# A change to a kernel

A Trainium2 kernel in raw Bass. Each change is traced through the code before it is run; then its result is given, and at the end why.

## The inputs

The reference program's inputs, by name, type and shape:

~~~text
x: float32 [2, 2048, 512]
ctx_1024: float32 [2, 128, 512]
mask_Bx1x1xS2_ik0: int32 [2, 1, 1, 128]
L0_xattn_W_out: float32 [512, 512]
L0_ffn_proj_w: float32 [6, 512]
L0_ffn_anchors: float32 [6, 6]
L0_ffn_routing_temp: float32 []
L0_ffn_w1: float32 [6, 512, 256]
L0_ffn_w2: float32 [6, 256, 512]
~~~

## The kernel

This version passes the check below. Parts that the changes do not touch are left out, as marked.

~~~python
from contextlib import ExitStack
import concourse.bass as bass
from concourse import mybir
ALU = mybir.AluOpType
ACT = mybir.ActivationFunctionType
AX = mybir.AxisListType
F32 = mybir.dt.float32
F32R = mybir.dt.float32r
U32 = mybir.dt.uint32
I32 = mybir.dt.int32
P = 128
HEADS, HD = 16, 32
EXPERTS, HID = 6, 256
# ... lines 14 to 16 left out
def xattn_moe(nc, x, ctx_in, mask, w_out, proj_w, anchors, routing_temp, w1, w2, out):
    batches, seq, emb = x.shape
    keys = ctx_in.shape[1]
    kchunks = emb // P
    hpg = P // HD
    blk = 4 * P
    nblk = batches * seq // blk
    ntile = nblk * 4
    blk_per_batch = seq // blk
    scale = float(emb) ** -0.5
    halves = HID // P
    btiles = seq // P
    region = seq
    NT = (2 * seq + EXPERTS * (P - 1)) // P
# ... lines 31 to 34 left out
    rows = (EXPERTS - 1) * region + NT * P
# ... lines 36 to 41 left out
    R_BIAS = 3 * HD
    R_MAX = R_BIAS + 2
# ... lines 44 to 53 left out
    perm_d = dram("perm_d", [batches * rows, 1], I32)
# ... lines 55 to 58 left out
    with ctx:
        ctx.enter_context(nc.allow_non_contiguous_dma(reason="one mask value to a partition"))
        base = -(-nc.sbuf_base // 64) * 64
# ... lines 62 to 71 left out
        ident = sb("ident", [P, P])
        vals = sb("vals", [P, batches * kchunks, P])
        ones = sb("ones", [P, HD])
        fold = sb("fold", [P, EXPERTS])
        projT = sb("projT", [P, kchunks, HD])
        anc = sb("anc", [P, EXPERTS, 6])
        tri = sb("tri", [P, EXPERTS, EXPERTS])
        earlier = sb("earlier", [P, P])
        allones = sb("allones", [P, P])
        steps = sb("steps", [P, btiles])
        tileno = sb("tileno", [P, NT])
        expno = sb("expno", [P, EXPERTS])
        rank01 = sb("rank01", [P, 2])
        before = sb("before", [P, 5, 4])
        token = sb("token", [P, blk_per_batch, 4])
        used = sb("used", [P, batches, blk_per_batch + 1, EXPERTS])
# ... lines 88 to 92 left out
        temp = sb("temp", [P, 1])
        tclip = sb("tclip", [P, 1])
        tinv = sb("tinv", [P, 1])
# ... lines 96 to 128 left out
        woH = sb("woH", [P, kchunks, emb], F32R)
        woL = sb("woL", [P, kchunks, emb], F32R)
# ... lines 131 to 164 left out
        maski = sb("maski", [P, batches, 1], I32)
# ... lines 166 to 169 left out
        pjraw = sb("pjraw", [EXPERTS, emb])
        zeros = sb("zeros", [P, batches * rows // P])
        cursor[0] = att_end
        ctok = sb("ctok", [P, batches, emb])
        kmask = sb("kmask", [P, batches, emb])
        ktok = sb("ktok", [P, batches, HEADS, P])
        woraw = sb("woraw", [P, kchunks, emb])
        assert cursor[0] <= mid_base
        cursor[0] = mid_base
        kss = sb("kss", [P, batches * kchunks, 6 * keys], F32R)
# ... lines 180 to 214 left out
        yg = sb("yg", [P, TAIL, 2, emb])
        x2c = sb("x2c", [P, CPI, emb])
        x2t = sb("x2t", [P, btiles, emb])
# ... lines 218 to 223 stand in the diff
        def sem(name):
# ... lines 225 to 231 stand in the diff
        s_kT, s_kss, s_vals, s_gap = sem("s_kT"), sem("s_kss"), sem("s_vals"), sem("s_gap")
        s_woT, s_woH, s_woL = sem("s_woT"), sem("s_woH"), sem("s_woL")
        s_pjT, s_pj = sem("s_pjT"), sem("s_pj")
        s_pool, s_dve, s_sync = sem("s_pool"), sem("s_dve"), sem("s_sync")
        x_in = sems("x_in", 4)
        st_done, mv_done = sem("st_done"), sem("mv_done")
        rstd_done, nmr_done = sem("rstd_done"), sem("nmr_done")
        xhi_done, xn_done, xlo_done = sem("xhi_done"), sem("xn_done"), sem("xlo_done")
        th_ready, tl_ready = sem("th_ready"), sem("tl_ready")
        qth_done, qtl_done = sem("qth_done"), sem("qtl_done")
        q_out = sems("q_out", 4)
        q_in = sems("q_in", 4)
        mx_ready, mx_done = sem("mx_ready"), sem("mx_done")
        nmh_done, nml_done = sem("nmh_done"), sem("nml_done")
        mt_ready, mt_done = sem("mt_ready"), sem("mt_done")
        m_in = sems("m_in", 4)
        sc_ready, exp_done = sem("sc_ready"), sem("exp_done")
        pv_done, sums_ready, den_done, rec_done, newton_done, at_done = (
            sem("pv_done"), sem("sums_ready"), sem("den_done"), sem("rec_done"), sem("newton_done"), sem("at_done"))
        at_out = sems("at_out", 4)
        att_in = sems("att_in", 4)
        xr_in, atH_done, atL_done = sem("xr_in"), sem("atH_done"), sem("atL_done")
        wo_done, out_ready, add_done = sem("wo_done"), sem("out_ready"), sem("add_done")
        st2_done, mv2_done, rs2_done, xn2_done = sem("st2_done"), sem("mv2_done"), sem("rs2_done"), sem("xn2_done")
        nmr2_done, zp_ready, zp_done = sem("nmr2_done"), sem("zp_ready"), sem("zp_done")
        t2_ready, t2_done = sem("t2_ready"), sem("t2_done")
        x2_out, xn_out = sem("x2_out"), sem("xn_out")
        z_ready, q_done, rt, rw, ldif_done, lexp_done, w_done = (
            sem("z_ready"), sem("q_done"), sem("rt"), sem("rw"), sem("ldif_done"), sem("lexp_done"), sem("w_done"))
        sel_done, pl, pl_ready, used_done, place_done, share_done, token_done, scattered = (
            sem("sel_done"), sem("pl"), sem("pl_ready"), sem("used_done"), sem("place_done"), sem("share_done"),
            sem("token_done"), sem("scattered"))
        s_zero, perm_zero, s_pos, tb, tab_done = sem("s_zero"), sem("perm_zero"), sem("s_pos"), sem("tb"), sem("tab_done")
        wr_in, wH_done, wL_done = sem("wr_in"), sem("wH_done"), sem("wL_done")
        s_pe = sem("s_pe")
        pidx_in, xg_in = sems("pidx_in", 4), sems("xg_in", 4)
        xt_ready, xh_done, xl_done = sem("xt_ready"), sem("xh_done"), sem("xl_done")
        up_ready, gel_done, ht_ready, hh_done, hl_done = (
            sem("up_ready"), sem("gel_done"), sem("ht_ready"), sem("hh_done"), sem("hl_done"))
        y_ready, yc_done, y_out = sem("y_ready"), sem("yc_done"), sems("y_out", 2)
        sidx_done, yg_in = sems("sidx_done", TAIL), sems("yg_in", TAIL)
        x2c_in, x2t_in = sems("x2c_in", CPI), sem("x2t_in")
        half_done, cmb_done, o_out, o2_out = sems("half_done", TAIL), sems("cmb_done", TAIL), sems("o_out", CPI), sem("o2_out")
        block = ctx.enter_context(nc.Block())
        def after(eng, semaphore, count):
            if not isinstance(count, int) or count > 0:
                eng.wait_ge(semaphore, count)
        def apart(eng, tick):
            eng.sem_inc(tick, 1)
        def live(v, n):
            return not isinstance(v, int) or 0 <= v < n
        def at(i, s, lag):
            return 4 * batches * i + (s - lag), batches * i + (s - lag) // 4, (s - lag) % 4
        def batch_of(s, lag):
            return (s - lag) // 4 % batches
        def block_of(i, s, lag):
            return batch_of(s, lag) * blk_per_batch + i + (s - lag) // (4 * batches)
# ... lines 289 to 300 stand in the diff
                iteration(i)
        def middle_loop(eng, body):
            for i in range(3):
                body(i)
            with eng.Fori(3, blk_per_batch + 2) as i:
                body(i)
            for i in range(blk_per_batch + 2, nblk + 3):
# ... lines 308 to 319 left out
        def expert_loop(eng, body):
# ... lines 321 to 328 left out
            with eng.Fori(C0 + 2, tiles // TPI - 1) as i:
# ... lines 330 to 332 left out
        combined = [btiles // CPI if k < CPI else 0 for k in range(TAIL)]
        def combine_loop(eng, body):
            body(0)
# ... lines 336 to 353 stand in the diff
                        sp.wait_ge(at_out[g], 16 * nblk)
                if live(i, nblk):
# ... lines 356 to 358 left out
            def step(i, s):
                w, n, t = at(i, s, 0)
                if live(w, ntile):
                    after(sp, xhi_done, w - 3)
                    after(sp, xn_done, w - 3)
                    sp.dma_start(xin[:, t, :], x_t[block_of(i, s, 0), t, :, :]).then_inc(x_in[t], 16)
                m, n, g = at(i, s, L_MT + SP_AHEAD)
                if live(m, ntile):
                    sp.wait_ge(mt_done, m + 1)
                    sp.dma_start(qst[R_MAX:R_MAX + 2, g, :, :].bitcast(F32), mhl[:, g % 2, :]).then_inc(m_in[g], 16)
                v, n, g = at(i, s, L_STORE + SP_AHEAD)
                if live(v, ntile):
                    sp.wait_ge(at_done, v + 1)
                    sp.dma_start(att_d[block_of(i, s, L_STORE + SP_AHEAD), g, :, :], atT[:, g % 2, :]).then_inc(at_out[g], 16)
                u, n, g = at(i, s, L_UNIT + SP_AHEAD)
                if live(u, ntile):
                    if isinstance(u, int) and u == 0:
                        sp.wait_ge(s_row1, 1)
                    for k in range(4):
                        sp.wait_ge(q_out[k], 32 * (n + 1))
                    apart(sp, s_sync)
                    after(sp, sc_ready, hpg * (u - 3))
                    q3 = qhi_d[n, g, :, :].rearrange("(h r) t -> r h t", r=HD)
                    sp.dma_start(qst[0:HD, g, :, :].bitcast(F32), q3).then_inc(q_in[g], 16)
                    sp.dma_start(qst[2 * HD:3 * HD, g, :, :].bitcast(F32), q3).then_inc(q_in[g], 16)
                    sp.dma_start(qst[HD:2 * HD, g, :, :].bitcast(F32),
                                 qlo_d[n, g, :, :].rearrange("(h r) t -> r h t", r=HD)).then_inc(q_in[g], 16)
                if isinstance(i, int) and (i, s) == (blk_per_batch + 1, 0):
                    for g in range(4):
                        sp.wait_ge(at_out[g], 16)
                    load_attention(0, range(4))
                    sp.dma_start(xres[:], x_t[0, :, :, :].rearrange("t p d -> p t d")).then_inc(xr_in, 16)
                w, n, t = at(i, s, L_TR + SP_AHEAD)
                if live(w, ntile):
                    sp.wait_ge(qth_done, w + 1)
                    sp.dma_start(qhi_d[n, :, :, t * P:(t + 1) * P].rearrange("k p t -> p k t"), qth[:, t % 2, :, :])\
                      .then_inc(q_out[t], 16)
# ... lines 396 to 402 stand in the diff
                if live(n, nblk):
                    sp.wait_ge(xn2_done, 4 * n + 4)
# ... lines 405 to 422 left out
            sp.wait_ge(perm_zero, 16)
            middle_loop(sp, middle)
            sp.wait_ge(xn_out, 16 * blk_per_batch)
            sp.wait_ge(scattered, 16 * 8 * blk_per_batch)
# ... lines 427 to 431 left out
            def load_tokens(row, p, n):
                after(sp, xg_in[p], 16 * n)
                apart(sp, s_sync)
                sp.dma_start(pidx[:, p, :].bitcast(I32), perm_d[bass.ds(row, P), :]).then_inc(pidx_in[p], 16)
# ... lines 436 to 438 left out
            def experts(i, combine=True):
# ... lines 440 to 447 left out
                for k in range(TPI):
# ... lines 449 to 459 left out
                    if not combine and k % 2:
                        c = 2 * (i - LEAD) + k // 2
                        sp.dma_start(x2t[:, at1(c), :].squeeze(1), x2_rows[btiles + c, :, :]).then_inc(x2t_in, 16)
# ... lines 463 to 472 left out
            def put_together(j):
                for k in range(TAIL):
                    if live(j - 1, btiles // TAIL):
                        c = TAIL * (j - 1) + k
                        sp.wait_ge(cmb_done[k], combined[k] + j)
                        sp.dma_start(out_rows[btiles + c, :, :], x2t[:, at1(c), :].squeeze(1)).then_inc(o2_out, 16)
            combine_loop(sp, put_together)
            for q in range(CPI):
                sp.wait_ge(o_out[q], 16 * (btiles // CPI))
            sp.wait_ge(o2_out, 16 * btiles)
        @block.gpsimd
        def _(pool):
            nc.gpsimd.memset(ident[:], 0.0).then_inc(s_ident, 1)
# ... lines 486 to 534 stand in the diff
                    pool.wait_ge(mv_done, w + 1)
                    after(pool, xhi_done, w - 3)
                    apart(pool, s_pool)
                    nc.gpsimd.tensor_scalar(vare1[:, t, :], mv1[:, t, 1:2], LN_EPS, None, ALU.add).then_inc(rstd_done, 1)
                    pool.wait_ge(rstd_done, 2 * w + 1)
                    nc.gpsimd.tensor_tensor(rstd1[:, t, :], vare1[:, t, :], nhalf[:, 0, :], ALU.pow).then_inc(rstd_done, 1)
                    pool.wait_ge(rstd_done, 2 * w + 2)
                    apart(pool, s_pool)
                    nc.gpsimd.tensor_scalar(nmr1[:, t, :], mv1[:, t, 0:1], rstd1[:, t, :], -1.0, ALU.mult, ALU.mult)\
                      .then_inc(nmr_done, 1)
                v, n, g = at(i, s, L_MAX)
                if live(v, ntile):
                    pool.wait_ge(mx_done, 4 * v + 4)
                    after(pool, mt_ready, v - 1)
                    apart(pool, s_pool)
                    nc.gpsimd.tensor_scalar(nmhl[:, g % 2, :, 0:hpg].bitcast(F32R), nmax[:, g % 2, :, :], 1.0, None,
                                            ALU.mult).then_inc(nmh_done, 1)
                    pool.wait_ge(nmh_done, v + 1)
                    nc.gpsimd.tensor_tensor(nmhl[:, g % 2, :, hpg:2 * hpg].bitcast(F32R), nmax[:, g % 2, :, :],
                                            nmhl[:, g % 2, :, 0:hpg], ALU.subtract).then_inc(nml_done, 1)
                w, n, t = at(i, s, L_NORM)
                if live(w, ntile):
                    pool.wait_ge(xn_done, w + 1)
                    pool.wait_ge(xhi_done, w + 1)
# ... lines 559 to 565 stand in the diff
                    pool.wait_ge(pidx_in[p], 16 * (n + 1))
                    after(pool, xt_ready, w - 3)
                    apart(pool, s_pool)
                    b = w // NT if isinstance(w, int) else int(combine)
                    nc.gpsimd.indirect_dma_start(xg[:, p, :], None, xn_d[b],
                                                 bass.IndirectOffsetOnAxis(ap=pidx[:, p, :], axis=0)).then_inc(xg_in[p], 16)
            def middle(i):
# ... lines 573 to 589 left out
                if live(n, nblk):
# ... lines 591 to 593 left out
                    if isinstance(n, int) and n == 0:
                        pool.wait_ge(perm_zero, 16)
# ... lines 596 to 601 left out
                if not isinstance(i, int) or 2 <= i <= EXPERTS + 1:
# ... lines 603 to 605 left out
                    nc.gpsimd.tensor_tensor(w1L[:, e, :, :], wraw[:, 0, :].rearrange("p (k h) -> p k h", k=kchunks),
                                            w1H[:, e, :, :], ALU.subtract).then_inc(wL_done, 1)
                    pool.wait_ge(wH_done, 2 * e + 2)
                    apart(pool, s_pool)
                    nc.gpsimd.tensor_tensor(w2L[:, e, :, :], wraw[:, 1, :].rearrange("p (j d) -> p j d", j=halves),
                                            w2H[:, e, :, :], ALU.subtract).then_inc(wL_done, 1)
# ... lines 612 to 621 left out
            def experts(i, combine=True):
                for k in range(TPI):
# ... lines 624 to 626 left out
                    if combine and k in (0, TPI - 1) and live(j, btiles // CPI):
                        if isinstance(j, int) and j == 0 and q == 0:
                            for p in range(2):
                                pool.wait_ge(y_out[p], 16 * (NT // 2))
# ... lines 631 to 634 left out
            def put_together(j):
                for k in range(TAIL):
                    if live(j, btiles // TAIL):
                        fetch_outputs(1, (k, combined[k] + j))
# ... lines 639 to 655 stand in the diff
                    after(act, pv_done, v - 1)
                    nc.scalar.activation(prob[:, g % 2, h, :], ps[:, B_SC + h % 2, :], ACT.Exp, scale=scale)\
                      .then_inc(exp_done, 1)
            def step(i, s):
                v, n, g = at(i, s, L_SC)
                if live(v, ntile):
                    exps(v, g, (0, 1))
                m, mn, mg = at(i, s, L_MT)
                if live(m, ntile):
                    _, pn, pg = at(i, s, L_MT + 2)
                    act.wait_ge(mt_ready, m + 1)
                    after(act, m_in[pg], 16 * (pn + 1))
                    nc.scalar.activation(mhl[:, mg % 2, :], ps[0:2 * hpg, B_TL, :], ACT.Copy).then_inc(mt_done, 1)
                if live(v, ntile):
                    exps(v, g, (2, 3))
                f, fn, ft = at(i, s, L_NORM)
                if live(f, ntile):
                    act.wait_ge(nmr_done, f + 1)
                    act.wait_ge(x_in[ft], 16 * (fn + 1))
                    after(act, th_ready, f - 1)
                    after(act, xlo_done, f - 1)
                    nc.scalar.activation(xhi[:, ft % 2, :].bitcast(F32R), xin[:, ft, :], ACT.Identity,
                                         bias=nmr1[:, ft, :], scale=rstd1[:, ft, :]).then_inc(xhi_done, 1)
                w, wn, wt = at(i, s, L_TR)
                if live(w, ntile):
                    _, pn, pt = at(i, s, L_TR + 2)
                    act.wait_ge(th_ready, w + 1)
                    after(act, q_out[pt], 32 * (pn + 1))
                    nc.scalar.activation(qth[:, wt % 2, :, :], ps[:, B_TH, :].rearrange("p (k t) -> p k t", k=kchunks),
                                         ACT.Copy).then_inc(qth_done, 1)
                    act.wait_ge(tl_ready, w + 1)
                    nc.scalar.activation(qtl[:, wt % 2, :, :], ps[:, B_TL, :].rearrange("p (k t) -> p k t", k=kchunks),
                                         ACT.Copy).then_inc(qtl_done, 1)
                d, dn, dg = at(i, s, L_PV)
                if live(d, ntile):
                    act.wait_ge(sums_ready, d + 1)
                    after(act, rec_done, d)
                    nc.scalar.activation(lnden[:], ps[:, B_DEN, :], ACT.Ln).then_inc(den_done, 1)
# ... lines 694 to 701 stand in the diff
                    if g < 3:
                        after(act, wo_done, 3 * (i - 1) + g + 1)
                    else:
                        after(act, out_ready, 4 * i)
                    nc.scalar.activation(atH[:, g, :], attf[:, g, :], ACT.Copy).then_inc(atH_done, 1)
# ... lines 707 to 720 left out
            def middle(i):
                n = i - 2
                if live(n, nblk):
                    act.wait_ge(zp_ready, n + 1)
                    after(act, z_ready, n)
                    nc.scalar.activation(zpart[:], ps[:, B_ZP, :], ACT.Copy).then_inc(zp_done, 1)
# ... lines 727 to 755 left out
            def experts(i, combine=True):
                for k in range(TPI):
                    w, p, n = tl(i, k, L_T)
                    if live(w, tiles):
                        act.wait_ge(xt_ready, w + 1)
                        after(act, up_ready, w - 1)
                        nc.scalar.activation(xgH[:, p, :, :], ps[:, B_X + p, :].rearrange("p (k t) -> p k t", k=kchunks),
                                             ACT.Copy).then_inc(xh_done, 1)
# ... lines 764 to 769 left out
                    if live(w, tiles):
                        act.wait_ge(ht_ready, w + 1)
                        after(act, y_ready, w - 1)
                        nc.scalar.activation(hH[:, p, :, :], ps[:, B_H + p, 0:HID].rearrange("p (j t) -> p j t", j=halves),
                                             ACT.Copy).then_inc(hh_done, 1)
# ... lines 775 to 781 stand in the diff
                ins.then_inc(s_set, 1)
                dve.wait_ge(s_set, chain[0])
            link(nc.vector.tensor_scalar(m01[:], maski[:], 0.0, None, ALU.not_equal))
# ... lines 785 to 792 stand in the diff
                link(nc.vector.tensor_copy(ktok[:, b, :, 0:HD].bitcast(F32R), km))
                nc.vector.tensor_tensor(ktok[:, b, :, 2 * HD:3 * HD].bitcast(F32R), km, ktok[:, b, :, 0:HD], ALU.subtract)\
                  .then_inc(s_ktok, 1)
                nc.vector.tensor_copy(ktok[:, b, :, R_BIAS:R_BIAS + 1], bhi[:, b, :].unsqueeze(1).to_broadcast([P, HEADS, 1]))\
# ... lines 797 to 808 stand in the diff
                    after(dve, nml_done, v - 1)
                    nc.vector.tensor_reduce(nmax[:, g % 2, t, :],
                                            ps[:, B_MX + t % 2, :].rearrange("p (h k) -> p h k", h=hpg),
                                            axis=AX.X, op=ALU.max, negate=True).then_inc(mx_done, 1)
            def step(i, s):
                d, dn, dg = at(i, s, L_DIV)
                v, n, g = at(i, s, L_MAX)
                if live(d, ntile):
                    dve.wait_ge(rec_done, d + 1)
                    after(dve, at_done, d)
                    nc.vector.tensor_tensor(newton[:], ps[:, B_DEN, :], rden[:, dg % 2, :], ALU.mult).then_inc(newton_done, 1)
                    dve.wait_ge(newton_done, 2 * d + 1)
                    nc.vector.scalar_tensor_tensor(newton[:], newton[:], 2.0, rden[:, dg % 2, :], ALU.subtract, ALU.mult)\
                      .then_inc(newton_done, 1)
                if live(v, ntile):
                    maxima(v, g, (0,))
                if live(d, ntile):
                    _, pn, pg = at(i, s, L_DIV + 2)
                    dve.wait_ge(newton_done, 2 * d + 2)
                    dve.wait_ge(pv_done, d + 1)
                    after(dve, at_out[pg], 16 * (pn + 1))
                    nc.vector.scalar_tensor_tensor(atT[:, dg % 2, :], ps[:, B_NUM, :], -1.0, newton[:], ALU.mult, ALU.mult)\
                      .then_inc(at_done, 1)
                if live(v, ntile):
                    maxima(v, g, (1,))
                w, wn, t = at(i, s, L_STAT)
                if live(w, ntile):
                    dve.wait_ge(x_in[t], 16 * (wn + 1))
                    after(dve, mv_done, w - 3)
                    nc.vector.bn_stats(st1[:, t, :], xin[:, t, :]).then_inc(st_done, 1)
                f, fn, ft = at(i, s, L_NORM)
                if live(f, ntile):
                    dve.wait_ge(rstd_done, 2 * f + 2)
                    after(dve, xlo_done, f - 1)
                    nc.vector.tensor_scalar(xn[:, ft % 2, :], xin[:, ft, :], mv1[:, ft, 0:1], rstd1[:, ft, :],
                                            ALU.subtract, ALU.mult).then_inc(xn_done, 1)
                if live(w, ntile):
                    dve.wait_ge(st_done, w + 1)
                    after(dve, xn_done, w - 3)
                    apart(dve, s_dve)
# ... lines 849 to 855 stand in the diff
                    ins.then_inc(rt, 1)
                    dve.wait_ge(rt, RT * n + k)
                dve.wait_ge(q_done, n + 1)
                after(dve, share_done, n)
                link(nc.vector.tensor_tensor(qa[:], qr[:].unsqueeze(2).to_broadcast([P, 4, EXPERTS, 6]),
                                             anc[:].unsqueeze(1).to_broadcast([P, 4, EXPERTS, 6]), ALU.mult), 1)
                link(nc.vector.tensor_reduce(dot[:], qa[:], axis=AX.X, op=ALU.add), 2)
                link(nc.vector.tensor_scalar(dot[:], dot[:], 6.0, 0.5, ALU.subtract, ALU.mult), 3)
# ... lines 864 to 866 left out
                nc.vector.tensor_tensor(ldif[:], lgs[:], lmax[:].unsqueeze(2).to_broadcast([P, 4, EXPERTS]),
                                        ALU.subtract).then_inc(ldif_done, 1)
                mine = lgs[:].unsqueeze(3).to_broadcast([P, 4, EXPERTS, EXPERTS])
                other = lgs[:].unsqueeze(2).to_broadcast([P, 4, EXPERTS, EXPERTS])
                nc.vector.tensor_tensor(gt[:], other, mine, ALU.is_gt).then_inc(rt, 1)
# ... lines 872 to 877 left out
                def link(ins, k):
                    ins.then_inc(rw, 1)
                    dve.wait_ge(rw, RW * n + k)
# ... lines 881 to 899 left out
            def places(n):
# ... lines 901 to 906 left out
                nc.vector.tensor_tensor(used[:, b, at1(m + 1), :],
                                        ps[:, B_Z, PL0 + 4 * EXPERTS:PL0 + 5 * EXPERTS].unsqueeze(1),
                                        used[:, b, at1(m), :], ALU.add).then_inc(used_done, 1)
# ... lines 910 to 915 left out
                nc.vector.tensor_scalar(place_now[:, last, :, :], slot01[:], 0.0, float(batches * rows - 1), ALU.max, ALU.min).then_inc(place_done, 1)
                apart(dve, s_dve)
                nc.vector.tensor_copy(token_now[:, last, :], token[:, at1(m), :].squeeze(1)).then_inc(token_done, 1)
# ... lines 919 to 927 left out
            def split(i, g):
                if live(i, nblk):
                    dve.wait_ge(atH_done, 4 * i + g + 1)
                    nc.vector.tensor_tensor(atL[:, g, :], attf[:, g, :], atH[:, g, :], ALU.subtract).then_inc(atL_done, 1)
# ... lines 932 to 969 left out
            def link(ins):
                tabs[0] += 1
                ins.then_inc(tb, 1)
                dve.wait_ge(tb, tabs[0])
# ... lines 974 to 1007 left out
            def rows_of_tokens(b):
                dve.wait_ge(place_done, 2 * (b + 1) * blk_per_batch)
# ... lines 1010 to 1039 left out
            def experts(i, combine=True):
                for k in range(TPI):
                    w, p, n = tl(i, k, L_T)
                    if live(w, tiles):
                        dve.wait_ge(xh_done, w + 1)
                        nc.vector.tensor_tensor(xgL[:, p, :, :], ps[:, B_X + p, :].rearrange("p (k t) -> p k t", k=kchunks),
                                                xgH[:, p, :, :], ALU.subtract).then_inc(xl_done, 1)
                    w, p, n = tl(i, k, L_HT)
                    if live(w, tiles):
                        dve.wait_ge(hh_done, w + 1)
                        nc.vector.tensor_tensor(hL[:, p, :, :], ps[:, B_H + p, 0:HID].rearrange("p (j t) -> p j t", j=halves),
                                                hH[:, p, :, :], ALU.subtract).then_inc(hl_done, 1)
# ... lines 1052 to 1077 left out
            dve.wait_ge(x2t_in, 16 * btiles)
            def put_together(j):
                for k in range(TAIL):
                    c = TAIL * (j - 1) + k
                    if live(j - 1, btiles // TAIL):
                        add(x2t[:, at1(c), :].squeeze(1), (k, combined[k] + j - 1))
                    c = TAIL * j + k
                    if live(j, btiles // TAIL):
                        stage(btiles + c, (k, combined[k] + j))
            combine_loop(dve, put_together)
        @block.tensor
# ... lines 1089 to 1117 stand in the diff
                    for h in range(hpg):
                        o, c = h // 2 * 2 * keys, (h // 2 * 3 + h % 2) * keys
                        last = mm(ps[:, B_MX + t % 2, o:o + 2 * keys], qst[0:R_MAX, g, h, t * P:(t + 1) * P],
                                  kss[0:R_MAX, stack, c:c + 2 * keys], start=(h % 2 == 0), stop=(h % 2 == 1))
                    last.then_inc(mx_ready, 1)
            def scores_by_key(v, stack, g, heads):
                for h in heads:
                    after(pe, exp_done, hpg * v + h - 1)
# ... lines 1126 to 1128 left out
            def step(i, s):
# ... lines 1130 to 1167 left out
                if live(v, ntile):
                    pe.wait_ge(exp_done, hpg * v + hpg)
                    after(pe, newton_done, 2 * v - 1)
                    for h in range(hpg):
                        last = mm(ps[h * HD:(h + 1) * HD, B_DEN, :], ones[:], prob[:, g % 2, h, :], start=True, stop=True)
                    last.then_inc(sums_ready, 1)
                    after(pe, at_done, v)
                    for h in range(hpg):
# ... lines 1176 to 1182 stand in the diff
                    pe.wait_ge(atL_done, 4 * n + g + 1)
                    for t in range(4):
                        if g == 0:
                            after(pe, add_done, 4 * (n - 1) + t + 1)
                        o = ps[:, B_OUT + t, :]
                        mm(o, atH[:, g, t * P:(t + 1) * P], woH[:, g, :], start=(g == 0), stop=False)
                        mm(o, atH[:, g, t * P:(t + 1) * P], woL[:, g, :], start=False, stop=False)
                        last = mm(o, atL[:, g, t * P:(t + 1) * P], woH[:, g, :], start=False, stop=(g == 3))
# ... lines 1191 to 1301 left out
~~~

## The check

Each version is built for the chip and then run in the instruction-level simulator with its race detector on. The run must end, and the outputs must be finite and agree with the reference within bounds. A version can fail by a data race, a semaphore race, a deadlock, NaN or inf, wrong values, a read of memory that it has not written, or a refusal by the build. The simulator fills memory that was never written with NaN and refuses most reads of bytes that still belong to an earlier tile.

## Change 1, to the kernel above

~~~diff
--- before.py
+++ after.py
@@ -218,6 +218,7 @@
         assert cursor[0] <= exp_end
         ps = ctx.enter_context(nc.psum_tensor("ps", [P, 8, 512], F32))
         B_TH, B_TL, B_MX, B_SC, B_NUM, B_DEN = 0, 1, 2, 4, 6, 7
+        B_KT, B_WT = 2, 5
         B_OUT, B_T2, B_Z, B_ZP = 0, 4, 6, 7
         PL0 = P
         B_X, B_UP, B_H, B_Y = 0, 2, 4, 6
@@ -225,7 +226,7 @@
             return ctx.enter_context(nc.semaphore(name))
         def sems(name, n):
             return [sem(f"{name}{k}") for k in range(n)]
-        s_load = sem("s_load")
+        s_key, s_load = sem("s_key"), sem("s_load")
         s_ident, s_const, s_ktok0, s_row1 = sem("s_ident"), sem("s_const"), sem("s_ktok0"), sem("s_row1")
         s_set = sem("s_set")
         s_ktok = sem("s_ktok")
@@ -289,12 +290,14 @@
         L_LOAD, L_STAT, L_NORM, L_TR = -2, 0, 1, 2
         L_UNIT, L_MAX, L_MT, L_SC, L_PV, L_DIV, L_STORE = 6, 8, 9, 10, 11, 12, 13
         SP_AHEAD = 2
-        def attention_loop(eng, step, last):
+        def attention_loop(eng, step, last, setup):
             def iteration(i):
                 for s in range(4 * batches):
                     step(i, s)
-            for i in range(2):
-                iteration(i)
+            for s in range(4 * batches):
+                step(0, s)
+                setup(s)
+            iteration(1)
             with eng.Fori(2, blk_per_batch) as i:
                 iteration(i)
             for i in range(blk_per_batch, blk_per_batch + -(-last // (4 * batches)) + 1):
@@ -336,18 +339,23 @@
             with eng.Fori(1, btiles // TAIL) as j:
                 body(j)
             body(btiles // TAIL)
-        N_SETUP_LOADS = 1 + batches + 4
+        N_SETUP_LOADS = 4
+        WT0 = 4
+        assert batches * kchunks == 4 * batches and WT0 + kchunks == 4 * batches
         @block.sync
         def _(sp):
-            sp.dma_start(ctok[:], ctx_in.rearrange("b k d -> k b d")).then_inc(s_load, 16)
+            sp.dma_start(ctok[:], ctx_in.rearrange("b k d -> k b d")).then_inc(s_key, 16)
             for b in range(batches):
-                sp.dma_start(maski[:, b, :], mask[b, 0, :, :].rearrange("a k -> k a")).then_inc(s_load, 16)
-            sp.dma_start(woraw[:], w_out.rearrange("(c p) d -> p c d", p=P)).then_inc(s_load, 16)
-            sp.dma_start(pjraw[:], proj_w).then_inc(s_load, 16)
-            sp.dma_start(anc[:], anchors.partition_broadcast(P)).then_inc(s_load, 16)
-            sp.dma_start(temp[:], routing_temp.partition_broadcast(P)).then_inc(s_load, 16)
-            sp.wait_ge(s_zero, 1)
-            sp.dma_start(perm_d.rearrange("(p a) c -> p (a c)", p=P), zeros[:].bitcast(I32)).then_inc(perm_zero, 16)
+                sp.dma_start(maski[:, b, :], mask[b, 0, :, :].rearrange("a k -> k a")).then_inc(s_key, 16)
+            def setup(s):
+                if s == 0:
+                    sp.dma_start(woraw[:], w_out.rearrange("(c p) d -> p c d", p=P)).then_inc(s_load, 16)
+                    sp.dma_start(pjraw[:], proj_w).then_inc(s_load, 16)
+                    sp.dma_start(anc[:], anchors.partition_broadcast(P)).then_inc(s_load, 16)
+                    sp.dma_start(temp[:], routing_temp.partition_broadcast(P)).then_inc(s_load, 16)
+                if s == 7:
+                    sp.wait_ge(s_zero, 1)
+                    sp.dma_start(perm_d.rearrange("(p a) c -> p (a c)", p=P), zeros[:].bitcast(I32)).then_inc(perm_zero, 16)
             def load_attention(i, groups):
                 if isinstance(i, int) and i == 1 and 0 in groups:
                     for g in range(4):
@@ -396,7 +404,7 @@
                     sp.wait_ge(qtl_done, w + 1)
                     sp.dma_start(qlo_d[n, :, :, t * P:(t + 1) * P].rearrange("k p t -> p k t"), qtl[:, t % 2, :, :])\
                       .then_inc(q_out[t], 16)
-            attention_loop(sp, step, L_STORE + SP_AHEAD)
+            attention_loop(sp, step, L_STORE + SP_AHEAD, setup)
             def middle(i):
                 load_attention(i + 1, (0, 1, 2))
                 n = i - 2
@@ -486,49 +494,55 @@
             pool.wait_ge(s_ident, 1)
             nc.gpsimd.affine_select(out=ident[:], in_=ident[:], compare_op=ALU.not_equal, fill=1.0, base=0,
                                     pattern=[[-1, P]], channel_multiplier=1).then_inc(s_ident, 1)
-            nc.gpsimd.memset(ktok[:], 0.0).then_inc(s_ktok0, 1)
-            nc.gpsimd.memset(kss[:].rearrange("p s (a c k) -> p s a c k", a=2, c=3)[:, :, :, 1, :].bitcast(F32), 0.0)\
-              .then_inc(s_gap, 1)
-            nc.gpsimd.memset(ones[:], 1.0).then_inc(s_gap, 1)
-            nc.gpsimd.memset(projT[:], 0.0).then_inc(s_gap, 1)
-            nc.gpsimd.memset(fold[:], 0.0).then_inc(s_gap, 1)
-            pool.wait_ge(s_gap, 4)
-            for c in range(kchunks):
-                nc.gpsimd.affine_select(out=fold[:], in_=fold[:], compare_op=ALU.not_equal, fill=1.0, base=-HD * c,
-                                        pattern=[[-1, EXPERTS]], channel_multiplier=1).then_inc(s_gap, 1)
-                pool.wait_ge(s_gap, 5 + c)
+            nc.gpsimd.memset(ktok[:, :, :, R_MAX:P], 1.0).then_inc(s_ktok0, 1)
             nc.gpsimd.memset(nhalf[:], -0.5).then_inc(s_const, 1)
-            nc.gpsimd.memset(tri[:], 0.0).then_inc(s_const, 1)
-            pool.wait_ge(s_const, 2)
-            nc.gpsimd.affine_select(out=tri[:], in_=tri[:], compare_op=ALU.is_ge, fill=1.0, base=0,
-                                    pattern=[[-1, EXPERTS], [1, EXPERTS]], channel_multiplier=0).then_inc(s_const, 1)
-            nc.gpsimd.memset(zeros[:], 0.0).then_inc(s_zero, 1)
-            nc.gpsimd.memset(allones[:], 1.0).then_inc(s_pos, 1)
-            nc.gpsimd.memset(earlier[:], 1.0).then_inc(s_pos, 1)
-            nc.gpsimd.memset(before[:], 1.0).then_inc(s_pos, 1)
-            nc.gpsimd.iota(steps[:], pattern=[[P, btiles]], base=0, channel_multiplier=0,
-                           allow_small_or_imprecise_dtypes=True).then_inc(s_pos, 1)
-            nc.gpsimd.iota(tileno[:], pattern=[[1, NT]], base=0, channel_multiplier=0,
-                           allow_small_or_imprecise_dtypes=True).then_inc(s_pos, 1)
-            nc.gpsimd.iota(expno[:], pattern=[[1, EXPERTS]], base=0, channel_multiplier=0,
-                           allow_small_or_imprecise_dtypes=True).then_inc(s_pos, 1)
-            nc.gpsimd.iota(rank01[:], pattern=[[1, 2]], base=0, channel_multiplier=0,
-                           allow_small_or_imprecise_dtypes=True).then_inc(s_pos, 1)
-            nc.gpsimd.iota(token[:], pattern=[[blk, blk_per_batch], [P, 4]], base=0, channel_multiplier=1,
-                           allow_small_or_imprecise_dtypes=True).then_inc(s_pos, 1)
-            for b in range(batches):
-                nc.gpsimd.iota(used[:, b, 0, :], pattern=[[region, EXPERTS]], base=b * rows, channel_multiplier=0,
-                               allow_small_or_imprecise_dtypes=True).then_inc(s_pos, 1)
-            pool.wait_ge(s_pos, 8 + batches)
-            nc.gpsimd.affine_select(out=earlier[:], in_=earlier[:], compare_op=ALU.is_gt, fill=0.0, base=0,
-                                    pattern=[[1, P]], channel_multiplier=-1).then_inc(s_pos, 1)
-            nc.gpsimd.affine_select(out=before[:], in_=before[:], compare_op=ALU.is_gt, fill=0.0, base=0,
-                                    pattern=[[1, 5], [-1, 4]], channel_multiplier=0).then_inc(s_pos, 1)
+            pool.wait_ge(s_ident, 2)
             pool.wait_ge(s_ktok0, 1)
-            nc.gpsimd.memset(ktok[:, :, :, R_MAX:R_MAX + 2], 1.0).then_inc(s_ktok0, 1)
-            pool.wait_ge(s_ktok0, 2)
+            pool.wait_ge(s_const, 1)
             nc.gpsimd.memset(qst[R_BIAS:R_BIAS + 2, :, :, :].bitcast(F32), 1.0).then_inc(s_row1, 1)
             pool.wait_ge(s_row1, 1)
+            def setup(s):
+                if s == 0:
+                    nc.gpsimd.memset(kss[:].rearrange("p s (a c k) -> p s a c k", a=2, c=3)[:, :, :, 1, :].bitcast(F32), 0.0)\
+                      .then_inc(s_gap, 1)
+                if s == 1:
+                    nc.gpsimd.memset(ones[:], 1.0).then_inc(s_gap, 1)
+                    nc.gpsimd.memset(projT[:], 0.0).then_inc(s_gap, 1)
+                    nc.gpsimd.memset(fold[:], 0.0).then_inc(s_gap, 1)
+                    pool.wait_ge(s_gap, 4)
+                    for c in range(kchunks):
+                        nc.gpsimd.affine_select(out=fold[:], in_=fold[:], compare_op=ALU.not_equal, fill=1.0, base=-HD * c,
+                                                pattern=[[-1, EXPERTS]], channel_multiplier=1).then_inc(s_gap, 1)
+                        pool.wait_ge(s_gap, 5 + c)
+                if s == 2:
+                    nc.gpsimd.memset(tri[:], 0.0).then_inc(s_const, 1)
+                    pool.wait_ge(s_const, 2)
+                    nc.gpsimd.affine_select(out=tri[:], in_=tri[:], compare_op=ALU.is_ge, fill=1.0, base=0,
+                                            pattern=[[-1, EXPERTS], [1, EXPERTS]], channel_multiplier=0).then_inc(s_const, 1)
+                    nc.gpsimd.memset(zeros[:], 0.0).then_inc(s_zero, 1)
+                if s == 3:
+                    nc.gpsimd.memset(allones[:], 1.0).then_inc(s_pos, 1)
+                    nc.gpsimd.memset(earlier[:], 1.0).then_inc(s_pos, 1)
+                    nc.gpsimd.memset(before[:], 1.0).then_inc(s_pos, 1)
+                    nc.gpsimd.iota(steps[:], pattern=[[P, btiles]], base=0, channel_multiplier=0,
+                                   allow_small_or_imprecise_dtypes=True).then_inc(s_pos, 1)
+                    nc.gpsimd.iota(tileno[:], pattern=[[1, NT]], base=0, channel_multiplier=0,
+                                   allow_small_or_imprecise_dtypes=True).then_inc(s_pos, 1)
+                    nc.gpsimd.iota(expno[:], pattern=[[1, EXPERTS]], base=0, channel_multiplier=0,
+                                   allow_small_or_imprecise_dtypes=True).then_inc(s_pos, 1)
+                    nc.gpsimd.iota(rank01[:], pattern=[[1, 2]], base=0, channel_multiplier=0,
+                                   allow_small_or_imprecise_dtypes=True).then_inc(s_pos, 1)
+                    nc.gpsimd.iota(token[:], pattern=[[blk, blk_per_batch], [P, 4]], base=0, channel_multiplier=1,
+                                   allow_small_or_imprecise_dtypes=True).then_inc(s_pos, 1)
+                    for b in range(batches):
+                        nc.gpsimd.iota(used[:, b, 0, :], pattern=[[region, EXPERTS]], base=b * rows, channel_multiplier=0,
+                                       allow_small_or_imprecise_dtypes=True).then_inc(s_pos, 1)
+                if s == 4:
+                    pool.wait_ge(s_pos, 8 + batches)
+                    nc.gpsimd.affine_select(out=earlier[:], in_=earlier[:], compare_op=ALU.is_gt, fill=0.0, base=0,
+                                            pattern=[[1, P]], channel_multiplier=-1).then_inc(s_pos, 1)
+                    nc.gpsimd.affine_select(out=before[:], in_=before[:], compare_op=ALU.is_gt, fill=0.0, base=0,
+                                            pattern=[[1, 5], [-1, 4]], channel_multiplier=0).then_inc(s_pos, 1)
             def step(i, s):
                 w, n, t = at(i, s, L_STAT)
                 if live(w, ntile):
@@ -559,7 +573,7 @@
                     after(pool, tl_ready, w - 1)
                     nc.gpsimd.tensor_tensor(xlo[:, t % 2, :].bitcast(F32R), xn[:, t % 2, :], xhi[:, t % 2, :], ALU.subtract)\
                       .then_inc(xlo_done, 1)
-            attention_loop(pool, step, L_MAX)
+            attention_loop(pool, step, L_MAX, setup)
             def gather(i, k, combine=True):
                 w, p, n = tl(i, k, 0, 4)
                 if live(w, tiles):
@@ -639,17 +653,21 @@
             combine_loop(pool, put_together)
         @block.scalar
         def _(act):
-            for k in range(batches * kchunks):
-                act.wait_ge(s_kT, k + 1)
-                nc.scalar.activation(kss[:, k, :].rearrange("p (a c k) -> p a c k", a=2, c=3)[:, :, 0:3:2, :],
-                                     ps[:, k, :].rearrange("p (a h k) -> p a h k", a=2, h=2), ACT.Copy).then_inc(s_kss, 1)
-            for c in range(kchunks):
-                act.wait_ge(s_woT, c + 1)
-                nc.scalar.activation(woH[:, c, :], ps[:, c, :], ACT.Copy).then_inc(s_woH, 1)
-            act.wait_ge(s_pjT, 1)
-            act.wait_ge(s_gap, 3)
-            nc.scalar.activation(projT[:, :, 0:EXPERTS], ps[:, 4, 0:kchunks * EXPERTS].rearrange("p (k e) -> p k e", k=kchunks),
-                                 ACT.Copy).then_inc(s_pj, 1)
+            nc.scalar.preload_act_table_set("natural_log_exp_and_others")
+            def setup(s):
+                act.wait_ge(s_kT, s + 1)
+                nc.scalar.activation(kss[:, s, :].rearrange("p (a c k) -> p a c k", a=2, c=3)[:, :, 0:3:2, :],
+                                     ps[:, B_KT + s % 3, :].rearrange("p (a h k) -> p a h k", a=2, h=2), ACT.Copy).then_inc(s_kss, 1)
+                c = s - WT0
+                if c >= 0:
+                    act.wait_ge(s_woT, c + 1)
+                    nc.scalar.activation(woH[:, c, :], ps[:, B_WT + c % 3, :], ACT.Copy).then_inc(s_woH, 1)
+                if c == kchunks - 1:
+                    act.wait_ge(s_pjT, 1)
+                    act.wait_ge(s_gap, 3)
+                    nc.scalar.activation(projT[:, :, 0:EXPERTS],
+                                         ps[:, B_WT + 1, 0:kchunks * EXPERTS].rearrange("p (k e) -> p k e", k=kchunks),
+                                         ACT.Copy).then_inc(s_pj, 1)
             def exps(v, g, heads):
                 for h in heads:
                     act.wait_ge(sc_ready, hpg * v + h + 1)
@@ -694,8 +712,7 @@
                     act.wait_ge(den_done, d + 1)
                     after(act, newton_done, 2 * (d - 1))
                     nc.scalar.activation(rden[:, dg % 2, :], lnden[:], ACT.Exp, scale=-1.0).then_inc(rec_done, 1)
-            nc.scalar.preload_act_table_set("natural_log_exp_and_others")
-            attention_loop(act, step, L_PV)
+            attention_loop(act, step, L_PV, setup)
             def split(i, g):
                 if live(i, nblk):
                     act.wait_ge(att_in[g], 16 * (i + 1))
@@ -775,7 +792,7 @@
             expert_loop(act, experts)
         @block.vector
         def _(dve):
-            dve.wait_ge(s_load, 16 * N_SETUP_LOADS)
+            dve.wait_ge(s_key, 16 * (1 + batches))
             chain = [0]
             def link(ins):
                 chain[0] += 1
@@ -785,8 +802,8 @@
             link(nc.vector.tensor_scalar(bias[:], m01[:], -1.0, MASKED, ALU.add, ALU.mult))
             link(nc.vector.tensor_copy(bhi[:].bitcast(F32R), bias[:]))
             link(nc.vector.tensor_tensor(blo[:].bitcast(F32R), bias[:], bhi[:], ALU.subtract))
-            dve.wait_ge(s_ktok0, 2)
-            for b in range(batches):
+            dve.wait_ge(s_ktok0, 1)
+            def stack_keys(b):
                 link(nc.vector.tensor_scalar(kmask[:, b, :], ctok[:, b, :], m01[:, b, :], None, ALU.mult))
                 km = kmask[:, b, :].rearrange("k (h d) -> k h d", h=HEADS)
                 nc.vector.tensor_copy(ktok[:, b, :, HD:2 * HD].bitcast(F32R), km).then_inc(s_ktok, 1)
@@ -797,12 +814,20 @@
                   .then_inc(s_ktok, 1)
                 nc.vector.tensor_copy(ktok[:, b, :, R_BIAS + 1:R_BIAS + 2],
                                       blo[:, b, :].unsqueeze(1).to_broadcast([P, HEADS, 1])).then_inc(s_ktok, 1)
-            nc.vector.tensor_copy(vals[:], ctok[:].rearrange("k b (g c) -> k (b g) c", g=kchunks)).then_inc(s_vals, 1)
-            link(nc.vector.tensor_scalar(tclip[:], temp[:], 0.1, None, ALU.max))
-            link(nc.vector.reciprocal(tinv[:], tclip[:]))
-            for c in range(kchunks):
-                dve.wait_ge(s_woH, c + 1)
-                nc.vector.tensor_tensor(woL[:, c, :], ps[:, c, :], woH[:, c, :], ALU.subtract).then_inc(s_woL, 1)
+            stack_keys(0)
+            def setup(s):
+                if 0 < s < batches:
+                    stack_keys(s)
+                if s == batches:
+                    nc.vector.tensor_copy(vals[:], ctok[:].rearrange("k b (g c) -> k (b g) c", g=kchunks)).then_inc(s_vals, 1)
+                if s == WT0 - 1:
+                    dve.wait_ge(s_load, 16 * N_SETUP_LOADS)
+                    link(nc.vector.tensor_scalar(tclip[:], temp[:], 0.1, None, ALU.max))
+                    link(nc.vector.reciprocal(tinv[:], tclip[:]))
+                c = s - WT0
+                if c >= 0:
+                    dve.wait_ge(s_woH, c + 1)
+                    nc.vector.tensor_tensor(woL[:, c, :], ps[:, B_WT + c % 3, :], woH[:, c, :], ALU.subtract).then_inc(s_woL, 1)
             def maxima(v, g, tiles):
                 for t in tiles:
                     dve.wait_ge(mx_ready, 4 * v + t + 1)
@@ -849,7 +874,7 @@
                     nc.vector.bn_aggr(mv1[:, t, :], st1[:, t, :]).then_inc(mv_done, 1)
                 if live(v, ntile):
                     maxima(v, g, (2, 3))
-            attention_loop(dve, step, L_DIV)
+            attention_loop(dve, step, L_DIV, setup)
             RT = 9
             def router_logits(n):
                 def link(ins, k):
@@ -1089,29 +1114,35 @@
         def _(pe):
             mm = nc.tensor.matmul
             pe.wait_ge(s_ident, 2)
-            pe.wait_ge(s_ktok, 4 * batches)
-            pe.wait_ge(s_set, 4 + 2 * batches)
-            for k in range(batches * kchunks):
+            def setup(s):
+                b, g = s // kchunks, s % kchunks
+                pe.wait_ge(s_ktok, 4 * (b + 1))
+                pe.wait_ge(s_set, 4 + 2 * (b + 1))
+                after(pe, s_kss, s - 2)
                 for h in range(hpg):
-                    last = nc.tensor.transpose(ps[:, k, h * keys:(h + 1) * keys],
-                                               ktok[:, k // kchunks, (k % kchunks) * hpg + h, :], ident[:])
+                    last = nc.tensor.transpose(ps[:, B_KT + s % 3, h * keys:(h + 1) * keys], ktok[:, b, g * hpg + h, :], ident[:])
                 last.then_inc(s_kT, 1)
-            for c in range(kchunks):
-                pe.wait_ge(s_kss, c + 1)
-                for r in range(kchunks):
-                    last = nc.tensor.transpose(ps[:, c, r * P:(r + 1) * P], woraw[:, r, c * P:(c + 1) * P], ident[:])
-                last.then_inc(s_woT, 1)
-            pe.wait_ge(s_kss, batches * kchunks)
-            for c in range(kchunks):
-                last = nc.tensor.transpose(ps[:, 4, c * EXPERTS:(c + 1) * EXPERTS], pjraw[:, c * P:(c + 1) * P],
-                                           ident[0:EXPERTS, 0:EXPERTS])
-            last.then_inc(s_pjT, 1)
-            pe.wait_ge(s_woL, kchunks)
-            pe.wait_ge(s_pj, 1)
-            pe.wait_ge(s_const, 3)
-            pe.wait_ge(s_pos, 10 + batches)
-            pe.wait_ge(s_gap, 4 + kchunks)
-            pe.wait_ge(s_vals, 1)
+                c = s - WT0
+                if c >= 0:
+                    if c == 0:
+                        pe.wait_ge(s_load, 16 * N_SETUP_LOADS)
+                    after(pe, s_woL, c - 2)
+                    for r in range(kchunks):
+                        last = nc.tensor.transpose(ps[:, B_WT + c % 3, r * P:(r + 1) * P], woraw[:, r, c * P:(c + 1) * P], ident[:])
+                    last.then_inc(s_woT, 1)
+                if c == kchunks - 1:
+                    pe.wait_ge(s_woL, 2)
+                    for r in range(kchunks):
+                        last = nc.tensor.transpose(ps[:, B_WT + 1, r * EXPERTS:(r + 1) * EXPERTS], pjraw[:, r * P:(r + 1) * P],
+                                                   ident[0:EXPERTS, 0:EXPERTS])
+                    last.then_inc(s_pjT, 1)
+                    pe.wait_ge(s_kss, batches * kchunks)
+                    pe.wait_ge(s_woL, kchunks)
+                    pe.wait_ge(s_pj, 1)
+                    pe.wait_ge(s_const, 3)
+                    pe.wait_ge(s_pos, 10 + batches)
+                    pe.wait_ge(s_gap, 4 + kchunks)
+                    pe.wait_ge(s_vals, 1)
             def scores_by_token(v, stack, g, tiles):
                 for t in tiles:
                     after(pe, mx_done, 4 * v + t - 1)
@@ -1176,7 +1207,7 @@
                         last = mm(ps[h * HD:(h + 1) * HD, B_NUM, :], vals[:, stack, h * HD:(h + 1) * HD], prob[:, g % 2, h, :],
                                   start=True, stop=True)
                     last.then_inc(pv_done, 1)
-            attention_loop(pe, step, L_PV)
+            attention_loop(pe, step, L_PV, setup)
             def project(n, g):
                 if live(n, nblk):
                     pe.wait_ge(atH_done, 4 * n + g + 1)
~~~

### Trace

1. Hunks in order.
   - Names `B_KT = 2`, `B_WT = 5` are added.
   - `s_key` is split from `s_load`.
   - `attention_loop` gains `setup`, run after `step(0, s)`.
   - SP: key and mask loads go to `s_key`. The four other loads move to setup(0), and the `perm_d` clear moves to setup(7).
   - Pool: `ktok` gets one memset over `R_MAX:P`. The constants move to setup(0) to setup(4).
   - ACT: `kss`, `woH` and `projT` copies go per step, in banks 2-4 and 5-7. The table preload moves up.
   - DVE: `stack_keys(0)` stays before the loop. Batch 1, `vals`, `tinv` and `woL` move into setup.
   - PE: transposes go per step, and the final waits move to setup(7).

2. Sizes. `assert batches * kchunks == 4 * batches and WT0 + kchunks == 4 * batches` gives kchunks = 4 and batches = 2, so s runs 0 to 7. Names and scope: `link` is rebound later in the DVE function (the `tabs` version), and `setup` looks it up at call time. `attention_loop(dve, step, L_DIV, setup)` runs before that later `def`, so the `s_set` version is used.

3. Question: do setup banks meet banks used by `step(0, s)`? Setup uses 2-4 for keys and 5-7 for `woraw`. In iteration 0 a stage is live only when s >= lag. `L_TR` = 2 is live from s=2 and ACT reads `B_TH`, `B_TL` (0, 1). `L_MAX` = 8, `L_MT` = 9, `L_SC` = 10, `L_PV` = 11 and `L_DIV` = 12 give negative tiles up to s = 7. PE's own lag lines are left out. The printed consumers of banks 2-7 start in iteration 1, and SP loads `qst` at lag 8, also iteration 1. The first reuse is therefore behind PE's setup(7).

4. Rotation of the key banks. s = 0..7 gives banks 2,3,4,2,3,4,2,3. PE runs `after(pe, s_kss, s - 2)`: at s=3 it waits for 1, the copy of s=0 from bank 2; at s=7 it waits for 5, the copy of s=4 from bank 3. Each wait names exactly the previous owner, so PE never writes a bank that ACT may still read. That matters because the Trainium skill's PSUM page says that two engines on one bank and quadrant collide without arbitration.

5. Rotation of the weight banks. c = 0..3 gives banks 5,6,7,5. At c=3 `after(pe, s_woL, c - 2)` waits for 1: DVE has finished bank 5, itself after `s_woH` 1, so ACT has too. The `pjraw` transposes go to bank 6 after `pe.wait_ge(s_woL, 2)`, the subtraction of c=1. ACT reads that bank after `s_pjT`, while DVE may be in bank 7 or 5. ACT and DVE never share a bank at once, since DVE waits for `s_woH` c+1 and PE refills banks 5 and 6 only after `s_woL` 1 and 2.

6. End of setup(7) on PE: `s_kss` 8, `s_woL` 4, `s_pj` 1, `s_const` 3, `s_pos` 12, `s_gap` 8, `s_vals` 1. These free banks 2-7 and publish all constants before iteration 1. Pool's increments: `s_gap` is 4 memsets + 4 selects = 8; `s_pos` is 3 memsets + 5 iotas + 2 for `used` + 2 selects = 12; `s_const` is 3. All counts are reachable.

7. Question: can the interleaving close a cycle?
   - ACT setup(s) waits for PE setup(s)'s first transposes, which wait for `s_ktok`, `s_set` and older `s_kss`.
   - PE setup(4) needs batch 1 from DVE setup(1), and `s_load` 64 from SP setup(0).
   - DVE setup(4) needs `woH` 1 from ACT setup(4), which needs PE setup(4).
   - At s=7 PE issues `s_woT` 4 before waiting for `s_woL` 2 (DVE setup(5)), and issues `s_pjT` before waiting for `s_pj`.
   - ACT's `s_gap` 3 comes from Pool setup(0) and setup(1).

   Every edge points to the same or an earlier stage, in an order each queue follows.

8. The step side of the same test. SP's load of tile s waits for `xhi_done` s-3, tile s-4, done at ACT stage s-3. ACT stage s needs `nmr_done` of tile s-1, from Pool stage s-1, whose `mv_done` comes from DVE stage s-1. ACT's `q_out` wait at s=4 is `32 * (0 + 1)`, given by SP in stage 4 after `qth_done` 1 and `qtl_done` from stage 2. SP setup(7) waits for `s_zero`, from Pool setup(2). No edge leads to a later stage.

9. `ktok` contents. R_MAX = 96 + 2 = 98. DVE writes 0:32, 32:64, 64:96, 96 and 97; Pool writes 98:128 with ones. All 128 columns exist before a transpose reads them. Columns 98 and 99 hold 1.0 as before, and 100:128 change from 0 to 1, becoming `kss` rows 100 to 127. The max matmul stops at `kss[0:R_MAX`. The operands of `scores_by_key` are left out; the printed writers of `qst` stop at row `R_MAX + 2` = 100, so a product over further rows has no printed second operand. Pool's write and DVE's are disjoint, and `dve.wait_ge(s_ktok0, 1)` carries Pool's order to PE through `s_ktok`.

10. DVE counts. Four links come before the stacks, and each stack adds two: 6 after batch 0, 8 after batch 1, matching `4 + 2 * (b + 1)`. `s_ktok` adds four per batch: 4 and 8. The `tclip` and `tinv` links reach 9 and 10 at setup(3). All increments of each semaphore come from DVE alone, whose queue the Trainium skill calls strict FIFO, and batch 1's links wait on earlier ones. Hence no later increment can stand in for an earlier one.

11. DMA semaphores. `s_key` has 3 loads and its wait is 48; `s_load` has 4 and its waits are 64. Both waits take the full total; the Trainium skill's DMA page warns that when two DMAs in flight share one semaphore, the later one's early completions can fill the count. `woraw` and `pjraw` are read by PE only after 64; `temp` by DVE after 64 at setup(3), with `anc` later on DVE. `ctok` and `maski` are read after 48.

12. Do setup buffers overlap attention buffers that now live at the same time? `ctok`, `kmask`, `ktok` and `woraw` start at `att_end` and are asserted to end by `mid_base`; `kss` starts there. The placement of `maski`, `pjraw` and `zeros` is left out. The earlier version read `zeros` by DMA with no `perm_zero` wait before the x loads. `attf` and `xres` load at (blk_per_batch + 1, 0), after `at_out`, which descends from PE's setup(7).

13. Pool and ACT remainder. `nhalf` is read after `pool.wait_ge(s_const, 1)`. The `qst` memset at partition 96 is unchanged in operand, and SP waits for `s_row1`. `perm_zero` is still awaited by SP and Pool before scatter work. Copy sits in every table set, per the ScalarE page, so the earlier preload serves the setup copies.

14. Forecast. No fault followed from the printed lines. The riskiest new access is the `pjraw` transpose into bank 6 while `woL` is still being formed; `pe.wait_ge(s_woL, 2)` closes it. Residual doubt lies in the unseen buffer placement and the `scores_by_key` row count. The version is expected to pass.

Verdict before the run: it passes the check (chance of passing: 86 in 100).

### Result

The version passed the check.

## Why change 1 passed

A near version failed with a data race:

~~~text
RaceCondition: Serialization hazard (Pool instruction with Q7 core 6 writing SBUF partitions 96-111 then Pool instruction with Q7 core 0 writing SBUF partitions 96-111): the earlier instruction is Pool instruction #9 and engine Pool is only synchronized with Pool instructions through #5 when the current instruction issues; two Q7 cores both reading, or both writing, the same 16 SBUF partitions at the same time can corrupt data and hang the Pool engine (seen on trn2 hardware). Make the Pool engine wait for the earlier instruction's completion before it issues the current one.
Earlier instruction:
[cut]
~~~

From that version to this one:

~~~diff
--- before.py
+++ after.py
@@ -497,7 +497,9 @@
             nc.gpsimd.memset(ktok[:, :, :, R_MAX:P], 1.0).then_inc(s_ktok0, 1)
             nc.gpsimd.memset(nhalf[:], -0.5).then_inc(s_const, 1)
+            pool.wait_ge(s_ident, 2)
+            pool.wait_ge(s_ktok0, 1)
+            pool.wait_ge(s_const, 1)
             nc.gpsimd.memset(qst[R_BIAS:R_BIAS + 2, :, :, :].bitcast(F32), 1.0).then_inc(s_row1, 1)
             pool.wait_ge(s_row1, 1)
-            pool.wait_ge(s_const, 1)
             def setup(s):
                 if s == 0:
~~~

The change could most easily have broken at `nc.gpsimd.memset(qst[R_BIAS:R_BIAS + 2, :, :, :].bitcast(F32), 1.0)`. `R_BIAS = 3 * HD` is 96, and a Pool operand's Q7 cores count from its start partition, so core 0 writes there. An operand starting at partition 0 has core 6 on partitions 96-111. The message states the deciding rule: Pool must wait for the earlier completion before two cores write the same 16 partitions. The Trainium skill's GPSIMD page agrees that consecutive Pool instructions are no barrier between the cores.

The change removes `pool.wait_ge(s_ktok0, 2)`, which stood right before this memset in the old kernel. It then puts the `ktok` and `nhalf` memsets directly in front. The passing version places `pool.wait_ge(s_ident, 2)`, `pool.wait_ge(s_ktok0, 1)` and `pool.wait_ge(s_const, 1)` before the `qst` memset. The near version lacks the first two there and has the third only after it. Its run reports core 6, Pool instruction #9, against core 0, with Pool synchronized only through #5. The message is cut before it names instruction #9; the printed full-height writes that the near version had not awaited there are the `affine_select` on `ident` and the `ktok` and `nhalf` memsets. `pool.wait_ge(s_row1, 1)` guards the next full-height Pool work.

On a chip. No chip run of this version is shown, and a pass in the simulator leaves that open.

The trace in hindsight. The forecast was right, but the place that broke in the near version was not examined. Step 13 came nearest: it names the `s_const` wait and the `qst` memset at partition 96, yet ties the wait only to the read of `nhalf` and never compares Q7 cores.

Steps 4 to 6 hold on a recount: banks 2-4 and 5-7, `s_gap` 8, `s_pos` 12, `s_const` 3.

Step 3 rested on left-out PE lag lines, step 9 on the hidden `scores_by_key` operands, and step 12 on unseen placement of `zeros`, `maski` and `pjraw`. The pass settles these doubts for the simulated run only.

To carry over. When Pool setup instructions are reordered, compare the start partitions of neighbours: if one begins at 96 and an earlier one at 0, check that Pool waits for the earlier one's completion before issuing the later.
